# A change to a kernel

A Trainium2 kernel in Tile for eight cores. Each change is traced through the code before it is run; then its result is given, and at the end why.

## The inputs

From the reference program:

~~~python
kernel_name = 'mk_macaron_d1_jaxref_r8_f65872'
~~~

The reference program's inputs, by name, type and shape, before any split over the cores:

~~~text
L0_attn_x: bfloat16 [16, 256, 128]
L0_attn_context: bfloat16 [2, 256, 96]
L0_attn_Wq: bfloat16 [128, 1024]
L0_attn_Wk: bfloat16 [96, 1024]
L0_attn_Wv: bfloat16 [96, 1024]
L0_attn_Wout: bfloat16 [1024, 128]
L0_attn_bout: bfloat16 [128]
L0_ffn_gate_w: bfloat16 [8, 128]
L0_ffn_gate_b: bfloat16 [8]
L0_ffn_expert_bias: bfloat16 [8]
L0_ffn_w1: bfloat16 [8, 128, 512]
L0_ffn_b1: bfloat16 [8, 512]
L0_ffn_w2: bfloat16 [8, 512, 128]
L0_ffn_b2: bfloat16 [8, 128]
~~~

## The kernel

This version passes the check below.

~~~python
from contextlib import ExitStack
from itertools import islice
from concourse import mybir
import concourse.masks as masks
F32 = mybir.dt.float32
BF16 = mybir.dt.bfloat16
I32 = mybir.dt.int32
ALU = mybir.AluOpType
ACT = mybir.ActivationFunctionType
AX = mybir.AxisListType
P = 128
D = 128
NCH = 4
NE = 8
NFF = 4
H = 8
NK = 4
C = 96
LOGIT_SCALE = 1.5 * (128 ** -0.5)
GROUPS = [(0, 1), (2, 3)]
VST = 130
SAFE = (64.0 / 1.5) ** 2
PIECES = [(0, 1), (2,), (3,)]
CAP = 96
FLAG = 2
F16 = mybir.dt.float16
GV = 512 + NK * VST
CORES = ("core_a", "core_b", "hbm")
def input_shard_spec():
    return {
        "L0_attn_x": (CORES, None, None),
        "L0_attn_Wq": (None, CORES),
        "L0_attn_Wk": (None, CORES),
        "L0_attn_Wv": (None, CORES),
        "L0_attn_Wout": (CORES, None),
    }
def kernel(tc, ins, outs):
    nc = tc.nc
    g = lambda k: ins[k][tuple(slice(None) for _ in ins[k].shape)]
    out = outs[0]
    with ExitStack() as st:
        cp = st.enter_context(tc.sbuf_pool(name="const", bufs=1))
        wk = st.enter_context(tc.sbuf_pool(name="work", bufs=2))
        ps = st.enter_context(tc.psum_pool(name="ps", bufs=1))
        def big(shape, dt=F32):
            return ps.tile(shape, dt, name="big", tag="big", bufs=4)
        def yt(shape, dt=F32):
            return ps.tile(shape, dt, name="yt", tag="yt", bufs=2)
        def sm(shape, dt=F32):
            return ps.tile(shape, dt, name="sm", tag="sm", bufs=2)
        x_sb = cp.tile([P, NCH, D], BF16, name="x_sb")
        xv = g("L0_attn_x").flatten_outer_dims().rearrange("(p c) d -> p c d", c=NCH)
        nc.sync.dma_start(out=x_sb[:], in_=xv)
        w1s = cp.tile([P, NE, 512], BF16, name="w1s")
        w1 = cp.tile([P, NE, 512], BF16, name="w1")
        w2 = cp.tile([P, NE, NFF, D], BF16, name="w2")
        def load_w1(e, n):
            nc.sync.dma_start(out=w1s[:, e:e + n, :], in_=g("L0_ffn_w1")[e:e + n].rearrange("e d f -> d e f"))
        def load_w2(e, n):
            nc.sync.dma_start(out=w2[:, e:e + n], in_=g("L0_ffn_w2")[e:e + n].rearrange("e (p j) d -> p e j d", j=NFF))
        zer = cp.tile([P, P], BF16, name="zer")
        nc.vector.memset(zer[:], 0.0)
        gw = cp.tile([NE, D], BF16, name="gw")
        nc.scalar.dma_start(out=gw[:], in_=g("L0_ffn_gate_w"))
        gb = cp.tile([P, 2, NE], BF16, name="gb")
        ctx_n = cp.tile([P, NK, C], BF16, name="ctx_n")
        idb = cp.tile([P, P], BF16, name="idb")
        masks.make_identity(nc, idb[:])
        b1z = cp.tile([P, 512], BF16, name="b1z")
        nc.vector.memset(b1z[:], 0.0)
        nc.scalar.dma_start(out=b1z[0:NE, :], in_=g("L0_ffn_b1"))
        wv = cp.tile([C, D], BF16, name="wv")
        wo = cp.tile([P, D], BF16, name="wo")
        wkk = cp.tile([C, D], BF16, name="wkk")
        wq = cp.tile([P, D], BF16, name="wq")
        b1r = cp.tile([P, NE - 2, 512], BF16, name="b1r")
        nc.gpsimd.memset(b1r[:], 0.0)
        load_w1(0, 2)
        nc.sync.dma_start(out=ctx_n[:], in_=g("L0_attn_context").flatten_outer_dims().rearrange("(p k) c -> p k c", k=NK))
        nc.sync.dma_start(out=wq[:], in_=g("L0_attn_Wq"))
        nc.sync.dma_start(out=wkk[:], in_=g("L0_attn_Wk"))
        nc.sync.dma_start(out=wv[:], in_=g("L0_attn_Wv"))
        load_w1(2, 2)
        nc.sync.dma_start(out=wo[:], in_=g("L0_attn_Wout"))
        nc.sync.dma_start(out=b1r[0:1, :, :], in_=g("L0_ffn_b1")[None, 2:NE, :])
        load_w2(0, 2)
        load_w2(2, 2)
        load_w1(4, 4)
        load_w2(4, 4)
        b2 = cp.tile([NE, D], BF16, name="b2")
        nc.sync.dma_start(out=b2[:], in_=g("L0_ffn_b2"))
        b2r = cp.tile([P, NE, D], BF16, name="b2r")
        nc.sync.dma_start(out=b2r[:], in_=g("L0_ffn_b2")[None, :, :].broadcast_to([P, NE, D]))
        bo = cp.tile([P, D], BF16, name="bo")
        nc.sync.dma_start(out=bo[:], in_=g("L0_attn_bout")[None, :].broadcast_to([P, D]))
        ones = cp.tile([P, P], BF16, name="ones")
        nc.vector.memset(ones[:], 1.0)
        eps = cp.tile([P, 1], F32, name="eps")
        nc.vector.memset(eps[:], 1e-5)
        pre = cp.tile([P, 4], BF16, name="pre")
        nc.scalar.activation(pre[:], ones[:, 0:4], ACT.Sqrt)
        mhalf = cp.tile([P, NCH], F32, name="mhalf")
        nc.vector.memset(mhalf[:], -0.5)
        gv = cp.tile([P, GV], BF16, name="gv")
        nc.gpsimd.dma_start(out=gb[:, 0, :], in_=g("L0_ffn_gate_b")[None, :].broadcast_to([P, NE]))
        nc.gpsimd.dma_start(out=gb[:, 1, :], in_=g("L0_ffn_expert_bias")[None, :].broadcast_to([P, NE]))
        rank = cp.tile([P, NCH, NE], F32, name="rank")
        tri = cp.tile([P, P], BF16, name="tri")
        ecb = cp.tile([P, NE], BF16, name="ecb")
        iot = cp.tile([P, NE * CAP], F16, name="iot")
        jcol = cp.tile([P, NE], F32, name="jcol")
        idh = cp.tile([P, P], F16, name="idh")
        oneh = cp.tile([P, P], F16, name="oneh")
        def route_consts():
            nc.gpsimd.iota(iot[:], pattern=[[1, NE * CAP]], base=0, channel_multiplier=0, allow_small_or_imprecise_dtypes=True)
            masks.make_upper_triangular(nc, tri[:], val=1.0, diag=False)
            nc.gpsimd.iota(jcol[:], pattern=[[CAP, NE]], base=0, channel_multiplier=0, allow_small_or_imprecise_dtypes=True)
            nc.gpsimd.tensor_scalar(ecb[:], jcol[:], 1.0 / P, None, ALU.mult)
        def more_consts():
            nc.gpsimd.tensor_copy(idh[:], idb[:])
            nc.gpsimd.tensor_copy(id32[:], idb[:])
            nc.gpsimd.tensor_copy(gwT32[:], gwT[:])
            nc.gpsimd.memset(oneh[:], 1.0)
            nc.gpsimd.iota(jcol[:], pattern=[[CAP, NE]], base=0, channel_multiplier=1, allow_small_or_imprecise_dtypes=True)
            nc.gpsimd.memset(gv[:, 512:].rearrange("p (k v) -> p k v", v=VST)[:, :, 128:130], 1.0)
        cmax = cp.tile([P, 3], F32, name="cmax")
        csum = cp.tile([P, 3], F32, name="csum")
        lg1 = cp.tile([P, NCH, NE], F32, name="lg1")
        amat = cp.tile([P, P], BF16, name="amat")
        ez = cp.tile([P, 4, P], BF16, name="ez")
        nc.vector.memset(ez[:], 0.0)
        gb32 = cp.tile([P, NE], F32, name="gb32")
        gwT = cp.tile([P, NE], BF16, name="gwT")
        gwT32 = cp.tile([P, NE], F32, name="gwT32")
        id32 = cp.tile([P, P], F32, name="id32")
        sgw = cp.tile([P, NE], F32, name="sgw")
        every = cp.tile([P, 8, GV], BF16, name="every")
        def fold_w1(e):
            f_p = big([P, 512])
            nc.tensor.matmul(f_p[:], amat[:], w1s[:, e, :], start=True, stop=e >= 2)
            if e < 2:
                nc.tensor.matmul(f_p[:], ez[:, e, :], b1z[:], start=False, stop=True)
                nc.scalar.copy(w1[:, e, :], f_p[:])
            else:
                nc.vector.tensor_tensor(w1[:, e, :], f_p[:], b1r[:, e - 2, :], ALU.add)
        ms4 = cp.tile([P, NCH, NE], F32, name="ms4")
        micro = []
        def tick():
            if micro and next(micro[0], micro) is micro:
                micro.clear()
        class Phase:
            pass
        def norm_stats(S, mv, rs, mid=None):
            n, cs, x = S.n, S.cs, S.x
            stats = wk.tile([P, n, 6], F32, name="stats")
            for i, c in enumerate(cs):
                nc.vector.bn_stats(stats[:, i, :], x[:, c, :])
            if mid is not None:
                mid()
            for i, c in enumerate(cs):
                nc.vector.bn_aggr(mv[:, i, :], stats[:, i, :])
            ve = wk.tile([P, n], F32, name="ve")
            if n == NCH:
                nc.scalar.activation(ve[:], mv[:, :, 1], ACT.Sqrt, bias=eps[:])
                nc.vector.tensor_tensor(ms4[:], sgw[:, None, :].broadcast_to([P, n, NE]), mv[:, :, 0:1].broadcast_to([P, n, NE]), ALU.mult)
                nc.vector.reciprocal(rs, ve[:])
                S.mv, S.rs = mv, rs
                return
            nc.vector.tensor_scalar(ve[:], mv[:, :, 1], 1e-5, None, ALU.add)
            nc.gpsimd.tensor_tensor(rs, ve[:], mhalf[:, 0:n], ALU.pow)
            S.mv, S.rs = mv, rs
        def norm_rows(S, one=False, eng=nc.vector):
            n, cs, x, mv, rs = S.n, S.cs, S.x, S.mv, S.rs
            f = 1 if one else 0
            if S.hi is None:
                S.hi = wk.tile([P, n, D], BF16, name="hi")
                if one:
                    nc.gpsimd.memset(S.hi[:, :, 0:1], 1.0)
            for i, c in enumerate(cs):
                eng.tensor_scalar(S.hi[:, i, f:], x[:, c, f:], mv[:, i, 0:1], rs[:, i:i + 1], ALU.subtract, ALU.mult)
        def act_rows(S, nmr):
            for i, c in enumerate(S.cs):
                nc.scalar.activation(S.hi[:, i, 1:], S.x[:, c, 1:], ACT.Identity, bias=nmr[:, i:i + 1], scale=S.rs[:, i:i + 1])
        def norm_T(S):
            n = S.n
            t_p = sm([P, n * P], BF16)
            for i in range(n):
                nc.tensor.transpose(t_p[:, i * P:(i + 1) * P], S.hi[:, i, :], idb[:])
            S.t_p = t_p
        def norm_hiT(S):
            S.hiT = wk.tile([P, S.n * P], BF16, name="hiT")
            nc.vector.tensor_copy(S.hiT[:], S.t_p[:])
        def norm_steps(S, one=False):
            S.hi = None
            mv = wk.tile([P, S.n, 2], F32, name="mv")
            rs = wk.tile([P, S.n], F32, name="rs")
            norm_stats(S, mv, rs[:])
            yield
            norm_rows(S, one=one)
            yield
            norm_T(S)
            norm_hiT(S)
            yield
        def gate_steps(S, low):
            n, cs, x = S.n, S.cs, S.x
            a = slice(cs[0], cs[-1] + 1)
            sh = [P, n, NE]
            T = lambda name, shape=sh, dt=F32: wk.tile(shape, dt, name=f"{name}{n}")
            src = [x[:, c, :] for c in cs]
            dt, idt, gwt = (F32, id32, gwT32) if low else (BF16, idb, gwT)
            t_p = sm([P, n * P], dt)
            for i, r in enumerate(src):
                nc.tensor.transpose(t_p[:, i * P:(i + 1) * P], r, idt[:])
            xT = T("xT", [P, n * P], dt)
            if S is TA:
                nc.vector.tensor_copy(xT[:], t_p[:])
            else:
                nc.scalar.copy(xT[:], t_p[:])
            yield
            lg_p = sm(sh)
            for i in range(n):
                nc.tensor.matmul(lg_p[:, i, :], xT[:, i * P:(i + 1) * P], gwt[:], start=True, stop=True)
            yield
            mv, rs = S.mv, S.rs
            ms = ms4
            if n != NCH:
                ms = T("ms")
                nc.vector.tensor_tensor(ms[:], sgw[:, None, :].broadcast_to(sh), mv[:, :, 0:1].broadcast_to(sh), ALU.mult)
            l0 = T("l0")
            nc.vector.tensor_tensor(l0[:], lg_p[:], ms[:], ALU.subtract)
            yield
            S.lg = lg1 if n == NCH else T("lg")
            if n == NCH:
                l1 = T("l1")
                nc.vector.tensor_tensor(l1[:], l0[:], rs[:, :, None].broadcast_to(sh), ALU.mult)
                nc.vector.tensor_tensor(S.lg[:], l1[:], gb32[:, None, :].broadcast_to(sh), ALU.add)
            else:
                for i in range(n):
                    nc.vector.scalar_tensor_tensor(S.lg[:, i, :], l0[:, i, :], rs[:, i:i + 1], gb32[:], ALU.mult, ALU.add)
            yield
            mx = T("mx", [P, n])
            nc.vector.tensor_reduce(mx[:], S.lg[:], op=ALU.max, axis=AX.X)
            yield
            S.oh = T("oh", sh, BF16)
            nc.vector.tensor_tensor(S.oh[:], S.lg[:], mx[:, :, None].broadcast_to(sh), ALU.is_ge)
            yield
        def route_steps(S, r):
            n, oh = S.n, S.oh
            sh = [P, n, NE]
            T = lambda name, shape=sh, dt=F32: wk.tile(shape, dt, name=f"{name}{n}")
            pos = sm(sh)
            nc.tensor.matmul(pos[:], ones[:], ecb[:, None, :].broadcast_to(sh), start=True, stop=False)
            nc.tensor.matmul(pos[:, 1::2, :], ones[:], oh[:, 0::2, :], start=False, stop=False)
            nc.tensor.matmul(pos[:], tri[:], oh[:], start=False, stop=True)
            ct = (yt if n == NCH else sm)([P, n // 2, NE])
            nc.tensor.matmul(ct[:], ones[:], oh[:, 0::2, :], start=True, stop=False)
            nc.tensor.matmul(ct[:], ones[:], oh[:, 1::2, :], start=False, stop=True)
            yield
            p1 = T("p1")
            nc.vector.tensor_tensor(p1[:], pos[:], oh[:], ALU.mult)
            yield
            sl = T("sl", [P, n])
            nc.vector.tensor_reduce(sl[:], p1[:], op=ALU.add, axis=AX.X)
            yield
            S.pd = T("pd", [P, n, NE * CAP], BF16)
            for i in range(n):
                nc.vector.tensor_scalar(S.pd[:, i, :], iot[:], sl[:, i:i + 1], None, ALU.is_equal)
                yield
            nc.vector.tensor_reduce(cmax[:, r:r + 1], ct[:], op=ALU.max, axis=AX.XY)
            nc.vector.tensor_reduce(csum[:, r:r + 1], ct[:], op=ALU.add, axis=AX.XY)
            yield
            dg = T("dg", [P, n, P], F16)
            for i in range(n):
                nc.gpsimd.tensor_scalar(dg[:, i, :], idh[:], sl[:, i:i + 1], None, ALU.mult)
            yield
            sr_p = sm([P, n * P])
            nc.tensor.matmul(sr_p[:], oneh[:], dg[:].rearrange("p n t -> p (n t)"), start=True, stop=True)
            sr = T("sr", [P, n * P], F16)
            nc.scalar.copy(sr[:], sr_p[:])
            yield
            S.pc = T("pc", [P, NE, n * P], BF16)
            for e in range(NE):
                nc.vector.tensor_scalar(S.pc[:, e, :], sr[:], jcol[:, e:e + 1], None, ALU.is_equal)
                yield
        class Sparse:
            def __init__(self, R, i0, S, acc, dst):
                self.R, self.i0, self.S, self.acc, self.dst = R, i0, S, acc, dst
                self.xg, self.hs, self.ys = {}, {}, {}
            def disp(self, q):
                xg_p = big([P, 4, CAP])
                for i in range(2):
                    nc.tensor.matmul(xg_p[:].rearrange("p e s -> p (e s)"), self.S.hi[:, i, :], self.R.pd[:, self.i0 + i, q * 4 * CAP:(q + 1) * 4 * CAP], start=i == 0, stop=i == 1)
                xg = self.xg[q] = wk.tile([P, 4, CAP], BF16, name="xg", bufs=4)
                nc.scalar.copy(xg[:], xg_p[:])
            def head(self, e):
                hs = self.hs[e] = wk.tile([P, NFF, CAP], BF16, name="hs", bufs=4)
                h_p = big([P, NFF, CAP])
                for j in range(NFF):
                    nc.tensor.matmul(h_p[:, j, :], w1[:, e, :].rearrange("d (p j) -> d j p", j=NFF)[:, j, :], self.xg[e // 4][:, e % 4, :], start=True, stop=True)
                nc.scalar.activation(hs[:], h_p[:], ACT.Relu)
            def tail(self, e):
                q, k = divmod(e, 2)
                if k == 0:
                    self.y_p = yt([P, 2, D])
                hs = self.hs.pop(e)
                for j in range(NFF):
                    nc.tensor.matmul(self.y_p[:CAP, k, :], hs[:, j, :], w2[:, e, j, :], start=j == 0, stop=j == NFF - 1)
                if k == 1:
                    ys = self.ys[q] = wk.tile([P, 2, D], BF16, name="ys", bufs=8)
                    nc.vector.tensor_tensor(ys[:CAP], self.y_p[:CAP], b2r[:CAP, q * 2:(q + 1) * 2, :], ALU.add)
            def comb(self, i):
                c_p = big([P, D])
                t = self.i0 + i
                for e in range(NE):
                    nc.tensor.matmul(c_p[:], self.R.pc[:CAP, e, t * P:(t + 1) * P], self.ys[e // 2][:CAP, e % 2, :], start=e == 0, stop=e == NE - 1)
                c = self.S.cs[i]
                nc.vector.scalar_tensor_tensor(self.dst(i), c_p[:], 0.5, self.S.x[:, c, :], ALU.mult, ALU.add)
        def ffn_setup(x, cs):
            S = Phase()
            S.x, S.cs, S.n = x, cs, len(cs)
            return S
        def onehot_T(S):
            N = S.n * P
            ot_p = sm([NE, N], BF16)
            for i in range(S.n):
                nc.tensor.transpose(ot_p[:, i * P:(i + 1) * P], S.ohb[:, i, :], idb[:])
            S.ohT = wk.tile([NE, N], BF16, name="ohT")
            nc.scalar.copy(S.ohT[:], ot_p[:])
        def add_b2(S, acc, first):
            b_p = sm([P, S.n, D])
            for i in range(S.n):
                nc.tensor.matmul(b_p[:, i, :], S.ohT[:, i * P:(i + 1) * P], b2[:], start=True, stop=True)
            if len(first) == S.n:
                a = slice(S.cs[0], S.cs[-1] + 1)
                nc.vector.tensor_tensor(acc[:, a, :], acc[:, a, :], b_p[:], ALU.add)
                return
            for i, c in enumerate(S.cs):
                src = acc if i in first else S.x
                nc.vector.tensor_tensor(acc[:, c, :], src[:, c, :], b_p[:, i, :], ALU.add)
        def ffn_main(S, acc, idx, dst=None, first=False, bias=(3, 5)):
            n = len(idx)
            N = n * P
            per = 512 // N
            tok = slice(idx[0] * P, (idx[-1] + 1) * P)
            def head(e):
                hs = wk.tile([P, NFF, N], BF16, name=f"hs{n}", bufs=3 if n > 1 else 4)
                for jj in range(0, NFF, per):
                    h_p = big([P, per, N])
                    for j in range(jj, jj + per):
                        nc.tensor.matmul(h_p[:, j - jj, :], w1[:, e, :].rearrange("d (p j) -> d j p", j=NFF)[:, j, :], S.hiT[:, tok], start=True, stop=True)
                    nc.scalar.activation(hs[:, jj:jj + per, :], h_p[:], ACT.Relu)
                return hs
            def tail(e, hs):
                y_p = yt([P, n, D])
                for i in range(n):
                    for j in range(NFF):
                        nc.tensor.matmul(y_p[:, i, :], hs[:, j, i * P:(i + 1) * P], w2[:, e, j, :], start=(j == 0), stop=(j == NFF - 1))
                for i, k in enumerate(idx):
                    c = S.cs[k]
                    src = S.x if first and e == 0 else acc
                    to = dst[:, i * D:(i + 1) * D] if (dst is not None and e == NE - 1) else acc[:, c, :]
                    nc.vector.scalar_tensor_tensor(to, y_p[:, i, :], S.ohh[:, k, e:e + 1], src[:, c, :], ALU.mult, ALU.add)
                if first and e == bias[0]:
                    onehot_T(S)
                if first and e == bias[1]:
                    add_b2(S, acc, idx)
            return head, tail
        def attn_phase(x, cs, acc):
            S = Phase()
            S.x, S.cs, S.n, S.acc = x, cs, len(cs), acc
            n, N = S.n, S.n * P
            def pro():
                a = slice(cs[0], cs[-1] + 1)
                yield from norm_steps(S)
                nc.gpsimd.tensor_tensor(acc[:, a, :], x[:, a, :], bo[:, None, :].broadcast_to([P, n, D]), ALU.add)
                yield
            def head(h):
                ex = wk.tile([P, NK, N], BF16, name="ex", bufs=3)
                for kk in range(0, NK, 2):
                    s_p = big([P, 2, N])
                    for k in (kk, kk + 1):
                        nc.tensor.matmul(s_p[:, k - kk, :], every[:, h, k * P:(k + 1) * P], S.hiT[:], start=True, stop=True)
                    nc.scalar.activation(ex[:, kk:kk + 2, :], s_p[:], ACT.Exp, scale=LOGIT_SCALE)
                return ex
            def tail(h, ex):
                o_p = yt([P, n, 256])
                for i in range(n):
                    for k in range(NK):
                        nc.tensor.matmul(o_p[:, i, 0:129], ex[:, k, i * P:(i + 1) * P], every[:, h, 512 + k * VST:512 + k * VST + 129], start=(k == 0), stop=(k == NK - 1))
                tick()
                rc = wk.tile([P, n, 1], F32, name="rc")
                nc.vector.reciprocal(rc[:], o_p[:, :, 128:129])
                tick()
                for i, c in enumerate(cs):
                    nc.vector.scalar_tensor_tensor(acc[:, c, :], o_p[:, i, 0:128], rc[:, i, :], acc[:, c, :], ALU.mult, ALU.add)
                    tick()
            return pro(), (head, tail)
        safe = cp.tile([P, 1], F32, name="safe")
        ctxT = cp.tile([C, NK * P], BF16, name="ctxT")
        wT = cp.tile([P, P + 2 * C], BF16, name="wT")
        qv = cp.tile([C, 2, P], BF16, name="qv")
        sq = cp.tile([P, 512], BF16, name="sq")
        def prep():
            t_p = sm([C, NK, P], BF16)
            for k in range(NK):
                nc.tensor.transpose(t_p[:, k, :], ctx_n[:, k, :], idb[:])
            nc.scalar.copy(ctxT[:], t_p[:].rearrange("c k p -> c (k p)"))
            yield
            t_p = sm([P, P + 2 * C], BF16)
            nc.tensor.transpose(t_p[:, 0:P], wq[:], idb[:])
            nc.tensor.transpose(t_p[:, P:P + C], wkk[:], idb[:C, :C])
            nc.tensor.transpose(t_p[:, P + C:], wv[:], idb[:C, :C])
            nc.scalar.copy(wT[:], t_p[:])
            yield
            m_p = sm([C, 2, P])
            nc.tensor.matmul(m_p[:, 0, :], wT[:, P:P + C], wT[:, 0:P], start=True, stop=True)
            nc.tensor.matmul(m_p[:, 1, :], wT[:, P + C:], wo[:], start=True, stop=True)
            nc.scalar.copy(qv[:], m_p[:])
            yield
            gg_p = big([P, 512])
            nc.tensor.matmul(gg_p[:], qv[:, 0, :], ctxT[:], start=True, stop=True)
            nc.scalar.copy(gv[:, 0:512], gg_p[:])
            vo_p = big([P, NK, D])
            for k in range(NK):
                nc.tensor.matmul(vo_p[:, k, :], ctxT[:, k * P:(k + 1) * P], qv[:, 1, :], start=True, stop=True)
            nc.scalar.copy(gv[:, 512:].rearrange("p (k v) -> p k v", v=VST)[:, :, 0:128], vo_p[:])
            yield
            with tc.collective(replica_groups=[list(range(8))], shared_outs=[every[:]], sems=1) as cc:
                (recv,) = cc.sems
                cc.remote_dma_broadcast_einops(every[:], gv[:], remote_sem=recv, repeat="R p f -> S p R f")
                cc.wait_inc(recv, 16, acquire=[every[:]])
            nc.gpsimd.tensor_tensor(sq[:], gv[:, 0:512], gv[:, 0:512], ALU.mult)
            yield
            n_p = big([P, 512])
            nc.tensor.matmul(n_p[:], ones[:], sq[:], start=True, stop=True)
            nm = cp.tile([P, 1], F32, name="nm")
            nc.vector.tensor_reduce(nm[:], n_p[:], op=ALU.max, axis=AX.X)
            nc.vector.tensor_scalar(safe[:], nm[:], SAFE, None, ALU.is_le)
            yield
        NG = len(GROUPS)
        x1 = [cp.tile([P, NCH, D], F32, name=f"x1_{i}") for i in range(NG)]
        x2 = [cp.tile([P, NCH, D], F32, name=f"x2_{i}") for i in range(NG)]
        x3 = [cp.tile([P, NCH, D], F32, name=f"x3_{i}") for i in range(NG)]
        width = [len(cs) * D + FLAG * (i == 0) for i, cs in enumerate(PIECES)]
        mine = [cp.tile([P, w], BF16, name=f"mine_{i}") for i, w in enumerate(width)]
        fulls = [cp.tile([P, 8, width[0]], BF16, name="full_a"), cp.tile([P, 8, 2 * D], BF16, name="full_b")]
        full = [fulls[0][:], fulls[1][:, :, 0:D], fulls[1][:, :, D:]]
        SA, SB = (ffn_setup(x_sb, cs) for cs in GROUPS)
        TA, TB = (ffn_setup(x2[i], cs) for i, cs in enumerate(GROUPS))
        attn = [attn_phase(x1[i], cs, x2[i]) for i, cs in enumerate(GROUPS)]
        S4 = ffn_setup(x_sb, (0, 1, 2, 3))
        def out_rows(c):
            j = [i for i, cs in enumerate(PIECES) if c in cs][0]
            k = c - PIECES[j][0]
            return mine[j][:, k * D:(k + 1) * D]
        F1 = [Sparse(S4, 2 * i, S, x1[i], lambda j, i=i: x1[i][:, 2 * i + j, :]) for i, S in enumerate((SA, SB))]
        F2 = [Sparse(S, 0, S, x3[i], lambda j, i=i: out_rows(2 * i + j)) for i, S in enumerate((TA, TB))]
        def sparse_pro(S, r):
            S.hi = None
            mv = wk.tile([P, S.n, 2], F32, name="mv")
            rs = wk.tile([P, S.n], F32, name="rs")
            gate = gate_steps(S, True)
            norm_stats(S, mv, rs[:])
            norm_rows(S, one=True, eng=nc.gpsimd)
            yield
            next(gate)
            yield
            yield from gate
            yield from route_steps(S, r)
        def advance(gen, k=1):
            for _ in range(k):
                if next(gen, StopIteration) is StopIteration:
                    return
        def exhaust(gen):
            for _ in gen:
                pass
        def chain(*gs):
            for x in gs:
                yield from x
        E = mybir.EngineType
        wup = big([P, P])
        def warm(k):
            for _ in range(k):
                nc.tensor.matmul(wup[:], zer[:], zer[:], start=True, stop=True)
        pr = prep()
        mv4 = cp.tile([P, NCH, 2], F32, name="mv4")
        rs4 = cp.tile([P, NCH], F32, name="rs4")
        S4.mv, S4.rs = mv4, rs4
        for i, S in enumerate((SA, SB)):
            S.mv, S.rs = mv4[:, 2 * i:2 * i + 2, :], rs4[:, 2 * i:2 * i + 2]
        for S in (SA, SB):
            S.hi = wk.tile([P, S.n, D], BF16, name="hi")
            nc.vector.memset(S.hi[:, :, 0:1], 1.0)
        gate = gate_steps(S4, False)
        def start():
            route_consts()
            nc.vector.tensor_copy(amat[:], idb[:])
            nc.vector.tensor_copy(ez[:, :, 0], idb[:, 0:4])
            nc.vector.memset(amat[0:1, :], -1.0)
            nc.vector.memset(amat[0:1, 0:1], 0.0)
            warm(19)
            g_p = yt([P, NE], BF16)
            nc.tensor.transpose(g_p[:], gw[:], idb[:NE, :NE])
            nc.scalar.copy(gwT[:], g_p[:])
            next(gate)
            s_p = yt([P, NE])
            nc.tensor.matmul(s_p[:], ones[:], gwT[:], start=True, stop=True)
            norm_stats(S4, mv4, rs4[:], lambda: nc.vector.tensor_copy(sgw[:], s_p[:]))
            norm_rows(SB, one=True, eng=nc.gpsimd)
            more_consts()
            nc.gpsimd.iota(rank[:], pattern=[[0, NCH], [-1, NE]], base=NE, channel_multiplier=0, allow_small_or_imprecise_dtypes=True)
            nc.vector.tensor_tensor(gb32[:], gb[:, 0, :], gb[:, 1, :], ALU.add)
            warm(5)
            next(gate)
            nc.vector.scalar_tensor_tensor(nmr[:], mv4[:, :, 0], -1.0, rs4[:], ALU.mult, ALU.mult)
            act_rows(SA, nmr[:, 0:2])
            fold_w1(0)
            fold_w1(1)
            advance(gate, 4)
            advance(route, 5)
            next(pr)
            F1[0].disp(0)
            F1[0].disp(1)
            fold_w1(2)
            next(pr)
            fold_w1(3)
            advance(route, 4)
            next(pr)
        nmr = cp.tile([P, NCH], F32, name="nmr")
        route = route_steps(S4, 0)
        fills = {}
        def at(u, gen, k=1):
            fills.setdefault(u, []).append((gen, k))
        def once(f, *a):
            f(*a)
            yield
        pending = []
        def run(u):
            for gen, k in fills.get(u, ()):
                advance(gen, k)
        pending = []
        def flush():
            while pending:
                t, a = pending.pop(0)
                t(*a)
        def unit(name, lag, head, tail, k):
            r = head(k)
            pending.append((tail, (k,) if r is None else (k, r)))
            run(f"{name}{k}m")
            while len(pending) > lag:
                t, a = pending.pop(0)
                t(*a)
            while micro:
                tick()
            run(f"{name}{k}")
        def ffn_units(F, name, lag=2):
            for e in range(NE):
                unit(name, lag, F.head, F.tail, e)
        def attn_units(m, name):
            for h in range(H):
                unit(name, 1, *m, h)
        pros = [a[0] for a in attn]
        rt = [sparse_pro(S, 1 + i) for i, S in enumerate((TA, TB))]
        for e in range(4, NE):
            at(f"F1A{e - 4}", once(fold_w1, e))
        at("F1A0", pr)
        at("F1A1", pr)
        at("F1A1", route)
        at("F1A3", route, 4)
        at("F1A5", route, 9)
        for e in (0, 1):
            at(f"F1A{6 + e}", once(F1[1].disp, e))
        for c in (0, 1):
            at("F1B2", once(F1[0].comb, c))
        for u, k in (("F1B2", 1), ("F1B5", 1), ("F1B.", 9)):
            at(u, pros[0], k)
        for c in (0, 1):
            at("F1B.", once(F1[1].comb, c))
        for u in (1, 3, 5, 6):
            at(f"AA{u}", pros[1])
        at("AA2", pr, 9)
        def short(gen, k):
            micro.append(islice(gen, k))
            yield
        def weave(*gens):
            gens = list(gens)
            while gens:
                for x in list(gens):
                    if next(x, gens) is gens:
                        gens.remove(x)
            yield
        a, b = rt
        at("AB0", a)
        at("AB1m", a)
        at("AB2m", a)
        at("AB2m", short(a, 4))
        at("AB4m", a)
        at("AB4m", short(a, 4))
        at("AB5m", a, 2)
        for q in (0, 1):
            at("AB6m", once(F2[0].disp, q))
        at("AB7m", a)
        at("AB.", b)
        at("F2A2", b)
        at("F2A2", a, 3)
        at("F2A3", b)
        at("F2A3", weave(islice(b, 4), islice(a, 5)))
        at("F2A6", b)
        at("F2A6", weave(islice(b, 4)))
        at("F2A.", once(F2[0].comb, 0))
        for q in (0, 1):
            at("F2A.", once(F2[1].disp, q))
        at("F2A.", once(F2[0].comb, 1))
        at("F2B0", b, 2)
        def flag():
            m = cp.tile([P, 1], F32, name="cmx")
            nc.vector.tensor_reduce(m[:], cmax[:], op=ALU.max, axis=AX.X)
            t = cp.tile([P, 1], F32, name="ctot")
            nc.vector.tensor_reduce(t[:], csum[:], op=ALU.add, axis=AX.X)
            nc.vector.tensor_scalar(t[:], t[:], 4.0 * 256, safe[:], ALU.is_equal, ALU.mult)
            nc.vector.tensor_scalar(mine[0][:, 2 * D:], m[:].broadcast_to([P, FLAG]), CAP + 0.5, t[:], ALU.is_le, ALU.mult)
            yield
        at("F2B0", flag())
        at("F2B3", b)
        at("F2B4", b, 4)
        at("F2B6", b, 4)
        with tc.manual_schedule(engines={E.PE, E.DVE, E.Activation, E.Pool}):
            start()
            ffn_units(F1[0], "F1A")
            ffn_units(F1[1], "F1B")
            flush()
            run("F1B.")
            attn_units(attn[0][1], "AA")
            attn_units(attn[1][1], "AB")
            flush()
            run("AB.")
            ffn_units(F2[0], "F2A", 3)
            flush()
            run("F2A.")
            ffn_units(F2[1], "F2B")
            flush()
            for c in (0, 1):
                F2[1].comb(c)
        ov = out[:, :, :].flatten_outer_dims().rearrange("(r p c) d -> p r c d", r=8, p=P)
        with tc.collective(replica_groups=[list(range(8))], shared_outs=[f[:] for f in fulls], sems=len(PIECES)) as cc:
            for i in range(len(PIECES)):
                cc.remote_dma_broadcast_einops(full[i], mine[i][:], remote_sem=cc.sems[i], repeat="R p f -> S p R f")
            for i in range(len(PIECES)):
                cc.wait_inc(cc.sems[i], 16, acquire=[full[i]])
        for i, cs in enumerate(GROUPS):
            nc.sync.dma_start(out=ov[:, :, cs[0]:cs[-1] + 1, :], in_=fulls[i][:, :, 0:2 * D].rearrange("p r (c d) -> p r c d", d=D))
        def attention_with_max(x, cs, acc):
            S = Phase()
            S.x, S.cs, S.n = x, cs, len(cs)
            for _ in norm_steps(S):
                pass
            a = slice(cs[0], cs[-1] + 1)
            nc.gpsimd.tensor_tensor(acc[:, a, :], x[:, a, :], bo[:, None, :].broadcast_to([P, S.n, D]), ALU.add)
            for h in range(H):
                for i, c in enumerate(cs):
                    s_p = big([P, 512])
                    nc.tensor.matmul(s_p[:], S.hiT[:, i * P:(i + 1) * P], every[:, h, 0:512], start=True, stop=True)
                    mx = wk.tile([P, 1], F32, name="amx")
                    nc.vector.tensor_reduce(mx[:], s_p[:], op=ALU.max, axis=AX.X)
                    nb = wk.tile([P, 1], F32, name="anb")
                    nc.vector.tensor_scalar(nb[:], mx[:], -LOGIT_SCALE, None, ALU.mult)
                    ex = wk.tile([P, 512], BF16, name="aex")
                    sums = wk.tile([P, 1], F32, name="asum")
                    nc.scalar.activation(ex[:], s_p[:], ACT.Exp, bias=nb[:], scale=LOGIT_SCALE, accum_out=sums[:])
                    t_p = sm([P, NK, P], BF16)
                    for k in range(NK):
                        nc.tensor.transpose(t_p[:, k, :], ex[:, k * P:(k + 1) * P], idb[:])
                    eT = wk.tile([P, NK, P], BF16, name="aeT")
                    nc.vector.tensor_copy(eT[:], t_p[:])
                    o_p = yt([P, D])
                    for k in range(NK):
                        nc.tensor.matmul(o_p[:], eT[:, k, :], every[:, h, 512 + k * VST:512 + k * VST + 128], start=(k == 0), stop=(k == NK - 1))
                    rc = wk.tile([P, 1], F32, name="arc")
                    nc.vector.reciprocal(rc[:], sums[:])
                    nc.vector.scalar_tensor_tensor(acc[:, c, :], o_p[:], rc[:], acc[:, c, :], ALU.mult, ALU.add)
        def gate_rows(S, lg):
            n = S.n
            T = lambda name, shape, dt=F32: wk.tile(shape, dt, name=f"{name}f")
            mx, wm = T("mx", [P, n]), T("wm", [P, n])
            nc.vector.tensor_reduce(mx[:], lg, op=ALU.max, axis=AX.X)
            wr = T("wr", [P, n, NE])
            for i in range(n):
                nc.vector.scalar_tensor_tensor(wr[:, i, :], lg[:, i, :], mx[:, i:i + 1], rank[:, i, :], ALU.is_ge, ALU.mult)
            nc.vector.tensor_reduce(wm[:], wr[:], op=ALU.max, axis=AX.X)
            S.ohh, S.ohb = T("ohh", [P, n, NE]), T("ohb", [P, n, NE], BF16)
            for i in range(n):
                nc.vector.tensor_scalar(S.ohh[:, i, :], wr[:, i, :], wm[:, i:i + 1], 0.5, ALU.is_equal, ALU.mult)
            nc.vector.tensor_copy(S.ohb[:], S.ohh[:])
        okm = cp.tile([P, 1], F32, name="okm")
        nc.vector.tensor_reduce(okm[:], fulls[0][:, :, 2 * D], op=ALU.min, axis=AX.X)
        okv = cp.tile([P, 1], I32, name="okv")
        nc.vector.tensor_copy(okv[:], okm[:])
        ok = nc.values_load(okv[0:1, 0:1], min_val=0, max_val=1, skip_runtime_bounds_check_because="the result of comparisons")
        with tc.If(ok == 0, preferred_fallthrough_block=False):
            for i, cs in enumerate(GROUPS):
                S = (SA, SB)[i]
                S.hi = None
                norm_rows(S, one=True)
                norm_T(S)
                norm_hiT(S)
                gate_rows(S, lg1[:, cs[0]:cs[-1] + 1, :])
                head, tail = ffn_main(S, x1[i], (0, 1), first=True)
                for e in range(NE):
                    tail(e, head(e))
                attention_with_max(x1[i], cs, x2[i])
                S = ffn_setup(x2[i], cs)
                for _ in norm_steps(S, one=True):
                    pass
                for _ in gate_steps(S, True):
                    pass
                gate_rows(S, S.lg[:])
                for j, piece in enumerate(PIECES):
                    if piece[0] in cs:
                        head, tail = ffn_main(S, x3[i], [cs.index(c) for c in piece], dst=mine[j], first=piece[0] == cs[0])
                        for e in range(NE):
                            tail(e, head(e))
            with tc.collective(replica_groups=[list(range(8))], shared_outs=[f[:] for f in fulls], sems=len(PIECES)) as cc:
                for i in range(len(PIECES)):
                    cc.remote_dma_broadcast_einops(full[i], mine[i][:], remote_sem=cc.sems[i], repeat="R p f -> S p R f")
                for i in range(len(PIECES)):
                    cc.wait_inc(cc.sems[i], 16, acquire=[full[i]])
            for i, cs in enumerate(GROUPS):
                nc.sync.dma_start(out=ov[:, :, cs[0]:cs[-1] + 1, :], in_=fulls[i][:, :, 0:2 * D].rearrange("p r (c d) -> p r c d", d=D))
~~~

## The check

Each version is built for the chip and then run in the instruction-level simulator with its race detector on. The run must end, and the outputs must be finite and agree with the reference within bounds. A version can fail by a data race, a semaphore race, a deadlock, NaN or inf, wrong values, a read of memory that it has not written, or a refusal by the build. The simulator fills memory that was never written with NaN and refuses most reads of bytes that still belong to an earlier tile. Tile gives a tile its slot at its first write; tiles of one tag take their slots in the order in which the code first writes them, while other ready work may be reordered; a deadlock over slots is found when the kernel is built.

## Change 1, to the kernel above

~~~diff
--- before.py
+++ after.py
@@ -73,8 +73,8 @@
         wo = cp.tile([P, D], BF16, name="wo")
         wkk = cp.tile([C, D], BF16, name="wkk")
         wq = cp.tile([P, D], BF16, name="wq")
-        b1r = cp.tile([P, NE - 2, 512], BF16, name="b1r")
-        nc.gpsimd.memset(b1r[:], 0.0)
+        b1r = [cp.tile([P, n, 512], BF16, name=f"b1r{n}") for n in (2, 4)]
+        nc.vector.memset(b1r[0][:], 0.0)
         load_w1(0, 2)
         nc.sync.dma_start(out=ctx_n[:], in_=g("L0_attn_context").flatten_outer_dims().rearrange("(p k) c -> p k c", k=NK))
         nc.sync.dma_start(out=wq[:], in_=g("L0_attn_Wq"))
@@ -82,11 +82,25 @@
         nc.sync.dma_start(out=wv[:], in_=g("L0_attn_Wv"))
         load_w1(2, 2)
         nc.sync.dma_start(out=wo[:], in_=g("L0_attn_Wout"))
-        nc.sync.dma_start(out=b1r[0:1, :, :], in_=g("L0_ffn_b1")[None, 2:NE, :])
+        nc.sync.dma_start(out=b1r[0][0:1, :, :], in_=g("L0_ffn_b1")[None, 2:4, :])
         load_w2(0, 2)
         load_w2(2, 2)
         load_w1(4, 4)
         load_w2(4, 4)
+        nc.gpsimd.dma_start(out=gb[:, 0, :], in_=g("L0_ffn_gate_b")[None, :].broadcast_to([P, NE]))
+        nc.gpsimd.dma_start(out=gb[:, 1, :], in_=g("L0_ffn_expert_bias")[None, :].broadcast_to([P, NE]))
+        tri = cp.tile([P, P], BF16, name="tri")
+        ecb = cp.tile([P, NE], BF16, name="ecb")
+        iot = cp.tile([P, NE * CAP], F16, name="iot")
+        jcol = cp.tile([P, NE], F32, name="jcol")
+        idh = cp.tile([P, P], F16, name="idh")
+        oneh = cp.tile([P, P], F16, name="oneh")
+        nc.gpsimd.iota(iot[:], pattern=[[1, NE * CAP]], base=0, channel_multiplier=0, allow_small_or_imprecise_dtypes=True)
+        masks.make_upper_triangular(nc, tri[:], val=1.0, diag=False)
+        nc.gpsimd.iota(jcol[:], pattern=[[CAP, NE]], base=0, channel_multiplier=0, allow_small_or_imprecise_dtypes=True)
+        nc.gpsimd.tensor_scalar(ecb[:], jcol[:], 1.0 / P, None, ALU.mult)
+        nc.gpsimd.memset(b1r[1][:], 0.0)
+        nc.sync.dma_start(out=b1r[1][0:1, :, :], in_=g("L0_ffn_b1")[None, 4:NE, :])
         b2 = cp.tile([NE, D], BF16, name="b2")
         nc.sync.dma_start(out=b2[:], in_=g("L0_ffn_b2"))
         b2r = cp.tile([P, NE, D], BF16, name="b2r")
@@ -102,20 +116,7 @@
         mhalf = cp.tile([P, NCH], F32, name="mhalf")
         nc.vector.memset(mhalf[:], -0.5)
         gv = cp.tile([P, GV], BF16, name="gv")
-        nc.gpsimd.dma_start(out=gb[:, 0, :], in_=g("L0_ffn_gate_b")[None, :].broadcast_to([P, NE]))
-        nc.gpsimd.dma_start(out=gb[:, 1, :], in_=g("L0_ffn_expert_bias")[None, :].broadcast_to([P, NE]))
         rank = cp.tile([P, NCH, NE], F32, name="rank")
-        tri = cp.tile([P, P], BF16, name="tri")
-        ecb = cp.tile([P, NE], BF16, name="ecb")
-        iot = cp.tile([P, NE * CAP], F16, name="iot")
-        jcol = cp.tile([P, NE], F32, name="jcol")
-        idh = cp.tile([P, P], F16, name="idh")
-        oneh = cp.tile([P, P], F16, name="oneh")
-        def route_consts():
-            nc.gpsimd.iota(iot[:], pattern=[[1, NE * CAP]], base=0, channel_multiplier=0, allow_small_or_imprecise_dtypes=True)
-            masks.make_upper_triangular(nc, tri[:], val=1.0, diag=False)
-            nc.gpsimd.iota(jcol[:], pattern=[[CAP, NE]], base=0, channel_multiplier=0, allow_small_or_imprecise_dtypes=True)
-            nc.gpsimd.tensor_scalar(ecb[:], jcol[:], 1.0 / P, None, ALU.mult)
         def more_consts():
             nc.gpsimd.tensor_copy(idh[:], idb[:])
             nc.gpsimd.tensor_copy(id32[:], idb[:])
@@ -123,8 +124,8 @@
             nc.gpsimd.memset(oneh[:], 1.0)
             nc.gpsimd.iota(jcol[:], pattern=[[CAP, NE]], base=0, channel_multiplier=1, allow_small_or_imprecise_dtypes=True)
             nc.gpsimd.memset(gv[:, 512:].rearrange("p (k v) -> p k v", v=VST)[:, :, 128:130], 1.0)
-        cmax = cp.tile([P, 3], F32, name="cmax")
-        csum = cp.tile([P, 3], F32, name="csum")
+        cmax = cp.tile([P, 4], F32, name="cmax")
+        csum = cp.tile([P, 4], F32, name="csum")
         lg1 = cp.tile([P, NCH, NE], F32, name="lg1")
         amat = cp.tile([P, P], BF16, name="amat")
         ez = cp.tile([P, 4, P], BF16, name="ez")
@@ -142,33 +143,27 @@
                 nc.tensor.matmul(f_p[:], ez[:, e, :], b1z[:], start=False, stop=True)
                 nc.scalar.copy(w1[:, e, :], f_p[:])
             else:
-                nc.vector.tensor_tensor(w1[:, e, :], f_p[:], b1r[:, e - 2, :], ALU.add)
-        ms4 = cp.tile([P, NCH, NE], F32, name="ms4")
+                nc.vector.tensor_tensor(w1[:, e, :], f_p[:], b1r[e // 4][:, e % 4 if e >= 4 else e - 2, :], ALU.add)
         micro = []
         def tick():
             if micro and next(micro[0], micro) is micro:
                 micro.clear()
         class Phase:
             pass
-        def norm_stats(S, mv, rs, mid=None):
+        def norm_stats(S, mv, rs):
             n, cs, x = S.n, S.cs, S.x
             stats = wk.tile([P, n, 6], F32, name="stats")
             for i, c in enumerate(cs):
                 nc.vector.bn_stats(stats[:, i, :], x[:, c, :])
-            if mid is not None:
-                mid()
             for i, c in enumerate(cs):
                 nc.vector.bn_aggr(mv[:, i, :], stats[:, i, :])
+            S.mv, S.rs = mv, rs
             ve = wk.tile([P, n], F32, name="ve")
-            if n == NCH:
+            if S is SA or S is SB:
                 nc.scalar.activation(ve[:], mv[:, :, 1], ACT.Sqrt, bias=eps[:])
-                nc.vector.tensor_tensor(ms4[:], sgw[:, None, :].broadcast_to([P, n, NE]), mv[:, :, 0:1].broadcast_to([P, n, NE]), ALU.mult)
-                nc.vector.reciprocal(rs, ve[:])
-                S.mv, S.rs = mv, rs
-                return
+                return ve
             nc.vector.tensor_scalar(ve[:], mv[:, :, 1], 1e-5, None, ALU.add)
             nc.gpsimd.tensor_tensor(rs, ve[:], mhalf[:, 0:n], ALU.pow)
-            S.mv, S.rs = mv, rs
         def norm_rows(S, one=False, eng=nc.vector):
             n, cs, x, mv, rs = S.n, S.cs, S.x, S.mv, S.rs
             f = 1 if one else 0
@@ -222,27 +217,23 @@
                 nc.tensor.matmul(lg_p[:, i, :], xT[:, i * P:(i + 1) * P], gwt[:], start=True, stop=True)
             yield
             mv, rs = S.mv, S.rs
-            ms = ms4
-            if n != NCH:
-                ms = T("ms")
-                nc.vector.tensor_tensor(ms[:], sgw[:, None, :].broadcast_to(sh), mv[:, :, 0:1].broadcast_to(sh), ALU.mult)
+            ms = T("ms")
+            nc.vector.tensor_tensor(ms[:], sgw[:, None, :].broadcast_to(sh), mv[:, :, 0:1].broadcast_to(sh), ALU.mult)
             l0 = T("l0")
             nc.vector.tensor_tensor(l0[:], lg_p[:], ms[:], ALU.subtract)
             yield
-            S.lg = lg1 if n == NCH else T("lg")
-            if n == NCH:
-                l1 = T("l1")
-                nc.vector.tensor_tensor(l1[:], l0[:], rs[:, :, None].broadcast_to(sh), ALU.mult)
-                nc.vector.tensor_tensor(S.lg[:], l1[:], gb32[:, None, :].broadcast_to(sh), ALU.add)
+            if low:
+                S.lg = T("lg")[:]
             else:
-                for i in range(n):
-                    nc.vector.scalar_tensor_tensor(S.lg[:, i, :], l0[:, i, :], rs[:, i:i + 1], gb32[:], ALU.mult, ALU.add)
+                S.lg = lg1[:, a, :]
+            for i in range(n):
+                nc.vector.scalar_tensor_tensor(S.lg[:, i, :], l0[:, i, :], rs[:, i:i + 1], gb32[:], ALU.mult, ALU.add)
             yield
             mx = T("mx", [P, n])
-            nc.vector.tensor_reduce(mx[:], S.lg[:], op=ALU.max, axis=AX.X)
+            nc.vector.tensor_reduce(mx[:], S.lg, op=ALU.max, axis=AX.X)
             yield
             S.oh = T("oh", sh, BF16)
-            nc.vector.tensor_tensor(S.oh[:], S.lg[:], mx[:, :, None].broadcast_to(sh), ALU.is_ge)
+            nc.vector.tensor_tensor(S.oh[:], S.lg, mx[:, :, None].broadcast_to(sh), ALU.is_ge)
             yield
         def route_steps(S, r):
             n, oh = S.n, S.oh
@@ -252,7 +243,7 @@
             nc.tensor.matmul(pos[:], ones[:], ecb[:, None, :].broadcast_to(sh), start=True, stop=False)
             nc.tensor.matmul(pos[:, 1::2, :], ones[:], oh[:, 0::2, :], start=False, stop=False)
             nc.tensor.matmul(pos[:], tri[:], oh[:], start=False, stop=True)
-            ct = (yt if n == NCH else sm)([P, n // 2, NE])
+            ct = sm([P, n // 2, NE])
             nc.tensor.matmul(ct[:], ones[:], oh[:, 0::2, :], start=True, stop=False)
             nc.tensor.matmul(ct[:], ones[:], oh[:, 1::2, :], start=False, stop=True)
             yield
@@ -448,12 +439,11 @@
         SA, SB = (ffn_setup(x_sb, cs) for cs in GROUPS)
         TA, TB = (ffn_setup(x2[i], cs) for i, cs in enumerate(GROUPS))
         attn = [attn_phase(x1[i], cs, x2[i]) for i, cs in enumerate(GROUPS)]
-        S4 = ffn_setup(x_sb, (0, 1, 2, 3))
         def out_rows(c):
             j = [i for i, cs in enumerate(PIECES) if c in cs][0]
             k = c - PIECES[j][0]
             return mine[j][:, k * D:(k + 1) * D]
-        F1 = [Sparse(S4, 2 * i, S, x1[i], lambda j, i=i: x1[i][:, 2 * i + j, :]) for i, S in enumerate((SA, SB))]
+        F1 = [Sparse(S, 0, S, x1[i], lambda j, i=i: x1[i][:, 2 * i + j, :]) for i, S in enumerate((SA, SB))]
         F2 = [Sparse(S, 0, S, x3[i], lambda j, i=i: out_rows(2 * i + j)) for i, S in enumerate((TA, TB))]
         def sparse_pro(S, r):
             S.hi = None
@@ -485,15 +475,28 @@
         pr = prep()
         mv4 = cp.tile([P, NCH, 2], F32, name="mv4")
         rs4 = cp.tile([P, NCH], F32, name="rs4")
-        S4.mv, S4.rs = mv4, rs4
         for i, S in enumerate((SA, SB)):
             S.mv, S.rs = mv4[:, 2 * i:2 * i + 2, :], rs4[:, 2 * i:2 * i + 2]
         for S in (SA, SB):
             S.hi = wk.tile([P, S.n, D], BF16, name="hi")
             nc.vector.memset(S.hi[:, :, 0:1], 1.0)
-        gate = gate_steps(S4, False)
+        nmr = cp.tile([P, NCH], F32, name="nmr")
+        route = [route_steps(S, i) for i, S in enumerate((SA, SB))]
+        def top1(S, gate, mid):
+            j = S.cs[0]
+            ve = norm_stats(S, S.mv, S.rs)
+            yield
+            if mid:
+                mid()
+            next(gate)
+            next(gate)
+            yield
+            nc.vector.reciprocal(S.rs, ve[:])
+            nm = nmr[:, j:j + 2]
+            nc.vector.scalar_tensor_tensor(nm, S.mv[:, :, 0], -1.0, S.rs, ALU.mult, ALU.mult)
+            yield
+            yield from gate
         def start():
-            route_consts()
             nc.vector.tensor_copy(amat[:], idb[:])
             nc.vector.tensor_copy(ez[:, :, 0], idb[:, 0:4])
             nc.vector.memset(amat[0:1, :], -1.0)
@@ -502,32 +505,48 @@
             g_p = yt([P, NE], BF16)
             nc.tensor.transpose(g_p[:], gw[:], idb[:NE, :NE])
             nc.scalar.copy(gwT[:], g_p[:])
-            next(gate)
+            gates = [gate_steps(S, False) for S in (SA, SB)]
+            for gate in gates:
+                next(gate)
             s_p = yt([P, NE])
             nc.tensor.matmul(s_p[:], ones[:], gwT[:], start=True, stop=True)
-            norm_stats(S4, mv4, rs4[:], lambda: nc.vector.tensor_copy(sgw[:], s_p[:]))
+            def consts():
+                nc.vector.tensor_copy(sgw[:], s_p[:])
+                nc.vector.tensor_tensor(gb32[:], gb[:, 0, :], gb[:, 1, :], ALU.add)
+            ta, tb = (top1(S, gate, consts if S is SA else None) for S, gate in zip((SA, SB), gates))
+            next(ta)
+            warm(5)
+            next(ta)
+            next(ta)
+            act_rows(SA, nmr[:, 0:2])
+            fold_w1(0)
+            next(tb)
+            next(ta)
+            next(ta)
+            next(tb)
+            next(ta)
+            ra, rb = route
+            next(ra)
+            fold_w1(1)
+            next(tb)
             norm_rows(SB, one=True, eng=nc.gpsimd)
             more_consts()
             nc.gpsimd.iota(rank[:], pattern=[[0, NCH], [-1, NE]], base=NE, channel_multiplier=0, allow_small_or_imprecise_dtypes=True)
-            nc.vector.tensor_tensor(gb32[:], gb[:, 0, :], gb[:, 1, :], ALU.add)
-            warm(5)
-            next(gate)
-            nc.vector.scalar_tensor_tensor(nmr[:], mv4[:, :, 0], -1.0, rs4[:], ALU.mult, ALU.mult)
-            act_rows(SA, nmr[:, 0:2])
-            fold_w1(0)
-            fold_w1(1)
-            advance(gate, 4)
-            advance(route, 5)
+            next(ra)
+            next(tb)
+            next(ra)
+            next(tb)
+            advance(ra, 2)
             next(pr)
             F1[0].disp(0)
             F1[0].disp(1)
             fold_w1(2)
+            next(tb)
             next(pr)
+            next(rb)
             fold_w1(3)
-            advance(route, 4)
+            advance(rb, 4)
             next(pr)
-        nmr = cp.tile([P, NCH], F32, name="nmr")
-        route = route_steps(S4, 0)
         fills = {}
         def at(u, gen, k=1):
             fills.setdefault(u, []).append((gen, k))
@@ -560,14 +579,19 @@
             for h in range(H):
                 unit(name, 1, *m, h)
         pros = [a[0] for a in attn]
-        rt = [sparse_pro(S, 1 + i) for i, S in enumerate((TA, TB))]
+        rt = [sparse_pro(S, 2 + i) for i, S in enumerate((TA, TB))]
         for e in range(4, NE):
             at(f"F1A{e - 4}", once(fold_w1, e))
         at("F1A0", pr)
         at("F1A1", pr)
-        at("F1A1", route)
-        at("F1A3", route, 4)
-        at("F1A5", route, 9)
+        ra, rb = route
+        at("F1A1", ra, 2)
+        at("F1A3", ra, 4)
+        at("F1A3", rb, 2)
+        at("F1A5", ra, 5)
+        at("F1A6", rb, 1)
+        for e in (0, 2, 4, 6):
+            at(f"F1B{e}", rb, 2)
         for e in (0, 1):
             at(f"F1A{6 + e}", once(F1[1].disp, e))
         for c in (0, 1):
@@ -713,7 +737,7 @@
                     pass
                 for _ in gate_steps(S, True):
                     pass
-                gate_rows(S, S.lg[:])
+                gate_rows(S, S.lg)
                 for j, piece in enumerate(PIECES):
                     if piece[0] in cs:
                         head, tail = ffn_main(S, x3[i], [cs.index(c) for c in piece], dst=mine[j], first=piece[0] == cs[0])
~~~

### Trace

1. The hunks in order.
 - `b1r` becomes two tiles, `[P, 2, 512]` and `[P, 4, 512]`. The first memset moves to the vector engine, and the DMA is split in two.
 - The `gb` loads and routing constants move out of `route_consts()` to straight code.
 - `cmax` and `csum` widen from 3 to 4 columns.
 - `fold_w1` gets a new index into `b1r`; `ms4` goes.
 - `norm_stats` loses `mid` and returns `ve` for SA and SB.
 - `gate_steps` works on n=2 only, and `S.lg` becomes an access pattern.
 - `ct` moves from tag `yt` to tag `sm`.
 - `S4` goes; F1 takes `Sparse(S, 0, S, ...)`.
 - New `top1` and a rewritten `start()` interleave `ta`, `tb`, `ra`, `rb`.
 - The fills are rewritten, `rt` uses columns 2 and 3, and the fallback passes `S.lg`.

2. `b1r`: does `b1r[e // 4][:, e % 4 if e >= 4 else e - 2, :]` stay in range? e=2 gives tile 0 index 0, e=3 gives tile 0 index 1, e=4 gives tile 1 index 0, e=7 gives tile 1 index 3. The DMAs bring rows 2:4 and 4:8. Each tile is zeroed whole and then gets row 0, and Tile orders the overlapping writes. It closes.

3. Constants: `jcol` is written with multiplier 0, read by `ecb`, then rewritten in `more_consts()`. Tile tracks the write-after-read. `idh`, `oneh`, `id32` and `gwT32` are still written in `more_consts()`, before `dg` and the low gates. `eps`, read by the Sqrt, is memset in the prologue. The GpSimd operands here all lie in SBUF, as the Trainium skill's PSUM page requires of that engine.

4. Flag arithmetic: the routes now write columns 0, 1, 2, 3. Each `csum` is 256 tokens, so the total is 1024 = `4.0 * 256`. No column is left unwritten, provided both routes reach their reduction, counted next.

5. Yields of `route_steps` at n=2: 1 pos and ct; 2 p1; 3 sl; 4 and 5 pd; 6 cmax and csum, the only readers of `ct`; 7 dg; 8 sr; 9 to 16 pc.
 - `ra`: `next` three times and `advance(ra, 2)` gives 5 in `start()`. F1A1 takes it to 7, F1A3 to 11, F1A5 to 16.
 - `rb`: 1 and then 4 gives 5 in `start()`. F1A3 takes it to 7, F1A6 to 8, and F1B0, 2, 4, 6 to 16.
 - The `pd` of SA exists before `F1[0].disp(0)`, and that of SB before F1A6. All `pc` exist before the combs at F1B2 and F1B. So no read comes before its write.

6. `top1`: the loop in `start()` does gate step 1 (transpose). The second `next` of `top1` does steps 2 and 3 (`lg_p`, `ms`, `l0`), after `consts` has written `sgw`. The third does the reciprocal and `nm`. The following three do lg, mx and oh. `next(ra)` follows the oh of SA, and `next(rb)` follows the oh of SB. `act_rows` follows `nm`, and `norm_rows(SB)` follows the reciprocal of SB. Names and values close.

7. Tag `sm` has `bufs=2`. First writes in code order inside `start()`:
 #1 t_p of SA, #2 t_p of SB, both released by ScalarE copies;
 #3 lg_p of SA, #4 lg_p of SB, both released by `l0`;
 #5 pos of SA, #6 ct of SA at the first `next(ra)`;
 #7 the first t_p of `prep`, #8 its second t_p;
 #9 pos of SB, #10 ct of SB at `next(rb)`;
 #11 m_p of `prep`.

8. Question: when does #6 free its slot? Its readers are the `cmax` and `csum` reductions, `nc.vector.tensor_reduce(cmax[:, r:r + 1], ct[:], ...)` and the one after it, step 6 of `ra`. In `start()`, `ra` stops at step 5. Step 6 comes from `at("F1A1", ra, 2)`, after all of `start()` and the F1A0 work. So one of the two slots is held through #7 to #11. Before the change, `ct` lay in `yt`, and `advance(route, 4)` brought its reduction inside `start()`.

9. Question: can #7 to #9 live on one slot? Taken from the free slots, #7 follows the release of #5 by p1, #8 follows the ScalarE copy of #7, and #9 follows the ScalarE copy of #8. That much would advance. If slots rotated strictly, #8 would already wait for #6.

10. Question: where does #10 go? The slots hold #6 (ct of SA) and #9 (pos of SB). #9 is released by `nc.vector.tensor_tensor(p1[:], pos[:], oh[:], ALU.mult)` of SB, the first step of `advance(rb, 4)`. The code order is `next(rb)`, `fold_w1(3)`, `advance(rb, 4)`.
 - TensorE: pos of SB, ct of SB, then the `fold_w1(3)` matmul into `f_p`.
 - VectorE: the `fold_w1(3)` add, which reads `f_p`, then p1 of SB.
 All of this stands under `tc.manual_schedule(engines={E.PE, E.DVE, E.Activation, E.Pool})`, which by its form keeps the written order on those engines. The Trainium skill's PSUM page says VectorE is a strict FIFO and that matmuls start and complete in program order.

11. The cycle: ct of SB waits for p1 of SB; p1 stands behind the `fold_w1(3)` add on VectorE; that add needs a matmul standing behind ct of SB on TensorE. The other slot waits for the F1A1 reduction, which is behind the same add. Nothing breaks the ring.

12. Could it resolve if p1 of SB went ahead of the add? Then #6 and #10 hold both slots at #11, `m_p`. #10 is read at F1A3 and #6 at F1A1. On VectorE the F1A1 reduction follows the `fold_w1(4)` add of F1A0, whose matmul follows `m_p` on TensorE. A second ring stands there, so one exchanged pair does not save the order.

13. Remaining places: `yt` now carries only g_p and s_p before the tails, which is lighter than before. `big` tiles are each read soon after writing. The n=2 tags are now shared with TA and TB, with the slot sized to the larger tile. The fallback's `S.lg` is an access pattern that `gate_rows` can slice. These close.

14. Forecast: values, indices and first writes hold. The slots of `sm` do not: three tiles, ct of SA, pos of SB and ct of SB, need two banks, with releases placed behind the waiter. The ring does not depend on timing as long as the written order is kept, so the build should report a deadlock over slots. The remaining doubt is whether the manual schedule lets VectorE work move forward.

Verdict before the run: it deadlocks (chance of passing: 10 in 100).

### Result

The version deadlocked.

~~~text
concourse.bass_interp.DeadlockException: Deadlock detected!
Tile sm_362 (needed by I-363, InstMatmult from kernel.py::247) is waiting for a slot of tag 'sm' (without tag= or offset=, a tile's tag is its name) of pool 'ps' (bufs=2); all of that tag's slots are held by sm_303, sm_358.
If the tiles on a line above must be live at the same time, raise bufs= for their tag or give some of them another tag.
Core 0, ins I-364, InstMatmult from kernel.py::248 deadlocked waiting for instruction I-363, InstMatmult from kernel.py::247 to start in instruction I-364
Core 0, ins I-366, InstMatmult from kernel.py::141 deadlocked waiting for instruction I-364, InstMatmult from kernel.py::248 to start in instruction I-366
Core 0, ins I-367, InstTensorTensor from kernel.py::146 deadlocked waiting for instruction I-366, InstMatmult from kernel.py::141 to complete in instruction I-367
Core 0, ins I-369, InstTensorTensor from kernel.py::251 deadlocked waiting for instruction I-367, InstTensorTensor from kernel.py::146 to start in instruction I-369
Core 0, ins I-371, InstTensorReduce from kernel.py::254 deadlocked waiting for instruction I-369, InstTensorTensor from kernel.py::251 to complete in instruction I-371
Core 0, ins I-373, InstTensorScalarPtr from kernel.py::258 deadlocked waiting for instruction I-371, InstTensorReduce from kernel.py::254 to complete in instruction I-373
Core 0, ins I-374, InstTensorScalarPtr from kernel.py::258 deadlocked waiting for instruction I-371, InstTensorReduce from kernel.py::254 to complete in instruction I-374
Core 0, ins I-374, InstTensorScalarPtr from kernel.py::258 deadlocked waiting for instruction I-373, InstTensorScalarPtr from kernel.py::258 to start in instruction I-374
Core 0, ins I-376, InstMatmult from kernel.py::407 deadlocked waiting for instruction I-366, InstMatmult from kernel.py::141 to start in instruction I-376
Core 0, ins I-376, InstMatmult from kernel.py::407 deadlocked waiting for in
~~~

## Trying a fix

Steps 8 to 12 found it: `sm_303` is `ct` of SA, `sm_358` is `pos` of SB, and `sm_362` is `ct` of SB, wanted by I-363. Both first-layer `ct` tiles need slots outside `sm`; `yt` is idle until the tails and held this tile before.

~~~diff
--- before.py
+++ after.py
@@ -244,5 +244,5 @@
             nc.tensor.matmul(pos[:, 1::2, :], ones[:], oh[:, 0::2, :], start=False, stop=False)
             nc.tensor.matmul(pos[:], tri[:], oh[:], start=False, stop=True)
-            ct = sm([P, n // 2, NE])
+            ct = (yt if r < 2 else sm)([P, n // 2, NE])
             nc.tensor.matmul(ct[:], ones[:], oh[:, 0::2, :], start=True, stop=False)
             nc.tensor.matmul(ct[:], ones[:], oh[:, 1::2, :], start=False, stop=True)
~~~

In `yt`, both `ct` tiles follow `g_p` and `s_p`, already read. SA's is reduced at F1A1, before `tail(0)` in unit 2; SB's at F1A3, before `tail(2)` in unit 4. Every remaining `sm` tile in `start()` has its reader written before its slot is needed again. PSUM still totals eight banks. The risk is a numeric or scheduling fault hidden behind the deadlock; the trace's counts make that the smaller part. Chance of passing: 86 in 100.

The patched version passed the check.

The run confirms that two slots of `yt` serve both first-layer `ct` tiles and that the second ring of step 12 is gone too; nothing ran on a chip. The patch cures the fault for the check and keeps the split routing. "`yt` is idle until the tails" is false: `g_p` and `s_p` are written there first, though read by then. "Both first-layer `ct` tiles need slots outside `sm`" is too strong: with SA's alone in `yt`, the written order leaves `sm` a slot each for `pos` and `ct` of SB, and `m_p` comes after p1 of SB. That smaller patch was not run. Until F1A3 SB's `ct` holds a slot for `y_p`; its reduction could stand earlier.

## Why change 1 failed

The message gives the rule: a tile waits until a slot of its tag is released, and the manually scheduled engines keep the written order. So when all slots of the tag are held, and the releasing read of each is written, on its own manually scheduled engine, behind work that depends on the waiting tile's first write or on an instruction queued behind that write, none of those reads ever comes. In the parent, one `ct` for all four chunks lay in `yt` by `(yt if n == NCH else sm)`, and its reductions stood inside `start()`.

On a chip. The build stops while the instructions are being ordered, so no program exists and nothing reaches a chip.

The trace in hindsight. Step 8 found the held slot and steps 10 and 11 closed the ring; the counts of steps 5 and 7 hold. Step 1 is false in saying that the `gb` loads move out of `route_consts()`: they stood outside it, in straight code, and only move earlier. Step 13 is false in "`big` tiles are each read soon after writing": `wup` is a `big` tile written by `warm` and read by no printed line. Step 10 took the kept order from the form of `manual_schedule`, a guess that the message's "to start" waits confirm. Step 9 left slot choice open; the message first stops at the `ct` of SB, so free slots are taken. The second ring of step 12 was not run by itself; the patched version lacks it, as no `ct` of SA or SB lies in `sm`.

To carry over. When tiles of a shared tag are added or reordered, as when one chain is split in two, list each tag's tiles in first-write order against `bufs`, and check whether a releasing read stands, on its in-order engine, behind work that depends on the waiting tile's first write or on an instruction queued behind that write.
